# A change to a kernel

A Trainium2 kernel in raw Bass. Each change is traced through the code before it is run; then its result is given, and at the end why.

## The inputs

From the reference program:

~~~python
kernel_name = 'mk_gps_d1_gnn_r8_eb5b8d'
~~~

The reference program's inputs, by name, type and shape:

~~~text
x: float32 [6250, 256]
src: int32 [106250]
dst: int32 [106250]
L0_gnn_weight: float32 [256, 256]
L0_gnn_attn_l: float32 [4, 64]
L0_gnn_attn_r: float32 [4, 64]
L0_mix_Wqkv: float32 [256, 768]
L0_mix_Wproj: float32 [256, 256]
L0_mix_bproj: float32 [256]
L0_mix_ln_g: float32 [256]
L0_mix_ln_b: float32 [256]
L0_mix_Wg1: float32 [256, 64]
L0_mix_bg1: float32 [64]
L0_mix_Wg2: float32 [64, 256]
L0_mix_bg2: float32 [256]
L0_ffn_Wr: float32 [256, 8]
L0_ffn_br: float32 [8]
L0_ffn_ln_g: float32 [8, 256]
L0_ffn_ln_b: float32 [8, 256]
L0_ffn_W1: float32 [8, 256, 1024]
L0_ffn_b1: float32 [8, 1024]
L0_ffn_W2: float32 [8, 1024, 256]
L0_ffn_b2: float32 [8, 256]
~~~

## The kernel

This version passes the check below. Parts that the changes do not touch are left out, as marked.

~~~python
import concourse.bass as bass
from concourse import mybir
from contextlib import ExitStack
from collections import namedtuple
P = 128
N, C = 6250, 256
NT = 50
NP = NT * P
LAST = N // P
NK = C // P
HG, DG = 4, 64
DM = 32
GH = C // 4
NE, HID = 8, 1024
HJ = HID // 2
HC = HJ // P
FT = (2 * N + NE * (P - 1)) // P
ROW = C + 2 * HG
WM = C + ROW + GH
EPS = 1e-5
BIG = 3.0e38
Tile = namedtuple("Tile", "t u i")
def back(tile, lag):
    t, u = tile.t - lag, (tile.u - lag) % 2
    if isinstance(t, int) and not 0 <= t < NT:
        return None
    return Tile(t, u, tile.i + (tile.u - lag - u) // 2)
def sweep(eng, last_lag, step):
    lead = 2 * ((last_lag + 1) // 2)
    for s in range(lead):
        step(Tile(s, s % 2, s // 2))
    with eng.Fori(lead // 2, NT // 2) as i:
        for u in range(2):
            step(Tile(2 * i + u, u, i))
    for s in range(NT, NT + last_lag):
        step(Tile(s, s % 2, s // 2))
def done(tile):
    return tile.t + 3
def freed(tile):
    return tile.t + 1
def landed(tile, each=16):
    return tile.i * each + 2 * each
def left(tile, each=16):
    return tile.i * each + each
def gps_layer(nc, x, edges, wk, wqT, wv, wgnn, attn, wproj, bproj, vecs, wg1, bg1, wg2,
              wr, br, flng, flnb, w1, b1, w2, b2, out, xt_table, al_table, x4_table, xb_table):
    fp32, i32 = mybir.dt.float32, mybir.dt.int32
    ALU = mybir.AluOpType
    ACT = mybir.ActivationFunctionType
    AX = mybir.AxisListType
    ds = bass.ds
    with ExitStack() as ctx:
        def sb(name, shape, dt=fp32):
            return ctx.enter_context(nc.sbuf_tensor(name, shape, dt))
        R1 = sb("R1", [P, 2 * NK * NP])
        kT_all, v_all = R1[:, 0:NK * NP], R1[:, NK * NP:2 * NK * NP]
        w1_all = R1[:, 0:NE * NK * HID]
        w1_tile = R1[:, NE * NK * HID:(NE + 2) * NK * HID].rearrange("p (u c) -> p u c", u=2)
        R2 = sb("R2", [P, NE * NK * HID])
        xnT_all, hg_all = R2[:, 0:NK * NP], R2[:, NK * NP:NK * NP + NT * GH]
        w2_all = R2
        RA = sb("RA", [P, NK * WM + NK * C + 2 * C])
        wm = RA[:, 0:NK * WM].rearrange("p (k c) -> p k c", k=NK)
        wk_sb = RA[:, NK * WM:NK * (WM + C)].rearrange("p (k c) -> p k c", k=NK)
        attn_sb = RA[:, NK * (WM + C):NK * (WM + C) + 2 * C].rearrange("p (s c) -> p s c", s=2)
        b2_all = RA[:, 0:NE * C]
        R3 = sb("R3", [P, 5120])
        def pair(at, width):
            return R3[:, at:at + 2 * width].rearrange("p (u c) -> p u c", u=2)
        x_sb, xn, xnT, xt_sb = pair(0, C), pair(512, C), pair(1024, C), pair(1536, ROW)
        sg, og, x2, x4 = pair(2064, C), pair(2576, C), pair(3088, C), pair(3600, C)
        tmp, hgT, hgb, hgpre = pair(4112, DG), pair(4240, P), pair(4496, GH), pair(4624, GH)
        ek, ekT = sg, og
        ttb = R3[:, 1024:1024 + NE * P]
        rv, ohb, far = (R3[:, a:a + 4 * w].rearrange("p (b c) -> p b c", b=4) for a, w in ((0, 2 * FT), (1050, P), (1562, FT)))
        xs = R3[:, 0:C]
        hidT = R3[:, 512:512 + 2 * HID].rearrange("p (u c) -> p u c", u=2)
        xsT, yw, y1 = pair(2560, C), pair(3072, C), R3[:, 3584:3584 + C]
        wqT_sb = sb("wqT_sb", [P, NK, C])
        R4 = sb("R4", [P, 2 * NK * C])
        wproj_sb, m1 = (R4[:, j * NK * C:(j + 1) * NK * C].rearrange("p (k c) -> p k c", k=NK) for j in range(2))
        wg2_sb = sb("wg2_sb", [GH, C])
        bproj_sb, bg1_sb, br_sb = sb("bproj_sb", [P, C]), sb("bg1_sb", [P, GH]), sb("br_sb", [P, NE])
        vec = sb("vec", [P, 3, NK])
        wr_sb = sb("wr_sb", [P, NK, NE])
        flng_sb, flnb_sb = sb("flng_sb", [P, NK * NE]), sb("flnb_sb", [P, NK * NE])
        b1_sb = sb("b1_sb", [P, NE * 2 * HC])
        ident, ones, upper = sb("ident", [P, P]), sb("ones", [P, P]), sb("upper", [P, P])
        cols = sb("cols", [P, P])
        ctx_bd = sb("ctx_bd", [P, NK, P])
        edges_i = sb("edges_i", [P, NT * 2], i32)
        idx = sb("idx", [P, 4], i32)
        st, mv = sb("st", [P, 2, 6]), sb("mv", [P, 2, 2])
        va, rs, r2 = (sb(n, [P, 2, w]) for n, w in (("va", 3), ("rs", 3), ("r2", 1)))
        cexp = sb("cexp", [P, 3])
        kmax, nkmax = sb("kmax", [P, NK, NT]), sb("nkmax", [P, NK])
        ksum, kinv = sb("ksum", [P, NK * NT]), sb("kinv", [P, 2, NK])
        g2, lg, sm = sb("g2", [P, 2, HG]), sb("lg", [P, 2, 3 * HG]), sb("sm", [P, 2, 4])
        TE = NT * NE
        logits = wqT_sb[:, :, :].rearrange("p k c -> p (k c)")[:, 0:TE]
        work, chosen, oh0, oh1 = (R3[:, 2048 + j * TE:2048 + (j + 1) * TE] for j in range(4))
        oh = [oh0, oh1]
        pos = R3[:, 2048 + 4 * TE:2048 + 5 * TE + NE]
# ... lines 104 to 111 left out
        dummy = sb("dummy_row", [P, 1])
        zrow = sb("zrow", [P, C])
        bank = [ctx.enter_context(nc.psum_tensor(f"bank{b}", [P, 512], fp32)) for b in range(8)]
        at_start = {}
        def counts(prefix, names, start):
            made = [ctx.enter_context(nc.semaphore(f"{prefix}_{n}")) for n in names.split()]
            for s in made:
                at_start[id(s)] = (s, start)
            return made
        a_stats, a_mv, a_va, a_pow, a_r2, a_xn, a_tr, a_xnT, a_all, a_xb = counts(
            "a", "stats mv va pow r2 xn tr xnT all xb", 2)
        a_kmm, a_vmm, a_gmm, a_kc, a_vc, a_row, a_hg, a_gelu = counts(
            "a", "kmm vmm gmm kc vc row hg gelu", 2)
        k_exp, k_tr, k_cp, k_mm = counts("k", "exp tr cp mm", 2)
        b_omm, b_htr, b_hgT, b_gmm, b_sg, b_og, b_pmm = counts("b", "omm htr hgT gmm sg og pmm", 2)
        b_hgb, b_idx, b_al, b_lk, b_alpha, b_exp = counts("b", "hgb idx al lk alpha exp", 2)
        b_g0, b_g1, b_g2, b_gn, b_mix, b_x2, b_stats, b_mv = counts("b", "g0 g1 g2 gn mix x2 stats mv", 2)
# ... lines 129 to 135 left out
        a_tab = counts("a", "tab0 tab1", 32)
        b_x2o, b_x4o = counts("b", "x2o0 x2o1", 16), counts("b", "x4o0 x4o1", 16)
        b_gat, (f_gat, f_add) = counts("b", "gat0 gat1", 0), counts("f", "gat add", 0)
        (s_w, s_pool, s_half, s_lnb, s_bg, s_bgc, s_prep, s_kmax, s_csum, s_ctx, s_m1, s_m1c, s_w1, s_w2, s_b2,
         s_r, s_chosen, s_tot, s_ttb, s_pos, s_diff, s_exp, s_low, s_table, s_slots, s_dummy) = counts(
            "s", "w pool half lnb bg bgc prep kmax csum ctx m1 m1c w1 w2 b2 r chosen tot ttb pos diff exp low table slots dummy", 0)
        s_held = counts("s", "held_dve held_pe held_pool", 0)
        block = ctx.enter_context(nc.Block())
        x_t, out_t, xt_t, al_t, x4_t, xb_t = (a.rearrange("(t p) c -> t p c", p=P)
                                        for a in (x, out, xt_table, al_table, x4_table, xb_table))
        def tile_of(all_tokens, k, tile):
            return all_tokens[:, ds(tile.t * P + k * NP, P)]
        @block.sync
        def _(sp):
            for t, a in ((wm[:, :, 0:C], wv), (wm[:, :, C:2 * C], wgnn), (wm[:, :, C + ROW:WM], wg1),
                         (wk_sb, wk), (attn_sb, attn), (wqT_sb, wqT), (wproj_sb, wproj), (wg2_sb, wg2),
                         (bproj_sb, bproj), (bg1_sb, bg1), (br_sb, br), (vec, vecs), (wr_sb, wr),
                         (flng_sb, flng), (flnb_sb, flnb), (b1_sb, b1), (edges_i, edges)):
                sp.dma_start(t if isinstance(t, bass.AP) else t[:], a).then_inc(s_w, 16)
            def load_a(s):
                sp.lower_val(s.t), sp.lower_val(freed(s)), sp.lower_val(landed(s))
                if e := back(s, 0):
                    sp.wait_ge(a_xn, freed(e))
                    sp.wait_ge(a_xb, freed(e))
                    sp.dma_start(x_sb[:, e.u, :], x_t[e.t, :, :]).then_inc(a_in[e.u], 16)
                if e := back(s, 1):
                    sp.lower_val(done(e)), sp.lower_val(e.t)
                    sp.wait_ge(a_xb, done(e))
                    sp.dma_start(xb_t[e.t, :, :], x2[:, e.u, :]).then_inc(a_xbo[e.u], 16)
            sweep(sp, 1, load_a)
            def rows_b(s):
                sp.lower_val(s.t), sp.lower_val(freed(s)), sp.lower_val(s.i)
                if e := back(s, 0):
                    sp.wait_ge(b_x2, freed(e))
                    sp.dma_start(x_sb[:, e.u, :], xb_t[e.t, :, :]).then_inc(b_in[e.u], 16)
                if e := back(s, 2):
                    sp.lower_val(done(e)), sp.lower_val(e.t)
                    sp.wait_ge(b_x2, done(e))
                    sp.dma_start(out_t[e.t, :, :], x2[:, e.u, :]).then_inc(b_x2o[e.u], 16)
                if e := back(s, 5):
                    sp.lower_val(done(e)), sp.lower_val(e.t)
                    sp.wait_ge(b_x4, done(e))
                    sp.dma_start(x4_t[e.t, :, :], x4[:, e.u, :]).then_inc(b_x4o[e.u], 16)
            sp.wait_ge(a_xn, NT + 2)
            for u in range(2):
                sp.wait_ge(a_xbo[u], 16 * (NT // 2 + 1))
            sweep(sp, 5, rows_b)
            sp.wait_ge(s_ctx, 1)
            sp.dma_start(w1_all, w1).then_inc(s_w1, 16)
            sp.dma_start(b2_all, b2).then_inc(s_b2, 16)
            sp.wait_ge(b_omm, NT + 2)
            sp.wait_ge(b_hgb, NT + 2)
            sp.dma_start(w2_all[:, :], w2).then_inc(s_w2, 16)
            sp.dma_start(out[NP:NP + P, :], zrow[:, :]).then_inc(s_dummy, 16)
            sp.wait_ge(s_dummy, 16)
            sp.wait_ge(f_add, 16 * FT)
            for u in range(2):
                sp.wait_ge(b_x2o[u], 16 * (NT // 2 + 1))
                sp.wait_ge(b_x4o[u], 16 * (NT // 2 + 1))
        @block.gpsimd
        def _(pool):
# ... lines 197 to 216 left out
            def power(s, va_sem, s_out, freed_by):
                pool.wait_ge(va_sem, done(s))
                pool.wait_ge(freed_by, freed(s))
                nc.gpsimd.tensor_tensor(rs[:, s.u, :], va[:, s.u, :], cexp[:, :], ALU.pow).then_inc(s_out, 1)
            def step_a(s):
                if back(s, 0):
                    pool.wait_ge(a_r2, freed(s))
                    power(s, a_va, a_pow, a_xn)
                if e := back(s, 1):
                    pool.wait_ge(a_pow, done(e))
                    pool.wait_ge(a_hg, freed(e))
                    nc.gpsimd.tensor_tensor(r2[:, e.u, :], rs[:, e.u, 1:2], rs[:, e.u, 2:3], ALU.mult).then_inc(a_r2, 1)
                if back(s, 0):
                    pool.wait_ge(a_in[s.u], landed(s))
                    pool.wait_ge(a_xbo[s.u], left(s))
                    nc.gpsimd.tensor_tensor(x2[:, s.u, :], x_sb[:, s.u, :], bproj_sb[:, :], ALU.add).then_inc(a_xb, 1)
            sweep(pool, 1, step_a)
            pool.wait_ge(s_ctx, 1)
            pool.wait_ge(s_w, 17 * 16)
            for u in range(2):
                pool.wait_ge(a_tab[u], 32 * (NT // 2 + 1))
            def step_b(s):
                if e := back(s, 4):
                    power(e, b_va, b_rstd, b_r2)
                if back(s, 0):
                    u = s.u
                    pool.wait_ge(b_gn, freed(s))
                    nc.gpsimd.tensor_copy(idx[:, 2 * u:2 * u + 2], edges_i[:, ds(s.t * 2, 2)]).then_inc(b_idx, 1)
                    pool.wait_ge(b_idx, done(s))
                    pool.sem_inc(s_held[2], 1)
                    nc.gpsimd.indirect_dma_start(out=xt_sb[:, u, :], out_offset=None, in_=xt_table,
                                                 in_offset=bass.IndirectOffsetOnAxis(ap=idx[:, 2 * u:2 * u + 1], axis=0)
                                                 ).then_inc(b_gat[u], 16)
                    nc.gpsimd.indirect_dma_start(out=g2[:, u, :], out_offset=None, in_=al_table,
                                                 in_offset=bass.IndirectOffsetOnAxis(ap=idx[:, 2 * u + 1:2 * u + 2], axis=0)
                                                 ).then_inc(b_gat[u], 16)
# ... lines 253 to 288 left out
        @block.scalar
        def _(act):
            def step_a(s):
                if back(s, 0):
                    act.wait_ge(a_tr, done(s))
                    act.wait_ge(a_gmm, freed(s))
                    nc.scalar.copy(xnT[:, s.u, :], bank[s.u][:, 0:C]).then_inc(a_xnT, 1)
                if e := back(s, 1):
                    u = e.u
                    act.wait_ge(a_kmm, done(e))
                    nc.scalar.copy(kT_all.rearrange("p (k n) -> p k n", k=NK)[:, :, ds(e.t * P, P)],
                                   bank[2 + u][:, 0:C].rearrange("p (k n) -> p k n", k=NK)).then_inc(a_kc, 1)
                    act.wait_ge(a_vmm, done(e))
                    nc.scalar.copy(v_all[:, ds(e.t * C, C)], bank[4 + u][:, 0:C]).then_inc(a_vc, 1)
                if e := back(s, 0):
                    nc.scalar.copy(xnT_all.rearrange("p (k n) -> p k n", k=NK)[:, :, ds(e.t * P, P)],
                                   bank[e.u][:, 0:C].rearrange("p (k n) -> p k n", k=NK)).then_inc(a_all, 1)
                if e := back(s, 3):
                    u = e.u
                    act.wait_ge(a_row, done(e))
                    act.dma_start(xt_t[e.t, :, :], xt_sb[:, u, :]).then_inc(a_tab[u], 16)
                    act.dma_start(al_t[e.t, :, :], xt_sb[:, u, C:C + HG]).then_inc(a_tab[u], 16)
                    act.wait_ge(a_hg, done(e))
                    nc.scalar.activation(hg_all[:, ds(e.t * GH, GH)], hgpre[:, u, :], ACT.Gelu).then_inc(a_gelu, 1)
            sweep(act, 3, step_a)
            act.wait_ge(s_kmax, 3)
            def step_k(s):
                act.wait_ge(k_tr, freed(s))
                for f in range(NK):
                    last = nc.scalar.activation(ek[:, s.u, f * P:(f + 1) * P], tile_of(kT_all, f, s), ACT.Exp,
                                                bias=nkmax[:, f:f + 1], accum_out=ksum[:, ds(s.t + f * NT, 1)])
                last.then_inc(k_exp, 1)
            sweep(act, 0, step_k)
            act.wait_ge(s_m1, 1)
            nc.scalar.copy(m1[:, :, :].rearrange("p k c -> p (k c)"), bank[4][:, 0:NK * C]).then_inc(s_m1c, 1)
            act.wait_ge(a_gelu, NT + 2)
            act.wait_ge(s_half, 2)
            def step_b(s):
                if e := back(s, 8):
                    act.wait_ge(b_lmm, done(e))
                    nc.scalar.copy(logits[:, ds(e.t * NE, NE)], bank[6 + e.u][:, C:C + NE]).then_inc(b_lc, 1)
                if e := back(s, 2):
                    act.wait_ge(b_alpha, done(e))
                    act.wait_ge(b_gn, freed(e))
                    nc.scalar.activation(sm[:, e.u, :], lg[:, e.u, HG:2 * HG], ACT.Exp, bias=lg[:, e.u, 2 * HG:2 * HG + 1],
                                         accum_out=lg[:, e.u, 2 * HG + 1:2 * HG + 2]).then_inc(b_exp, 1)
                if e := back(s, 0):
                    act.wait_ge(b_htr, freed(e))
                    nc.scalar.copy(hgb[:, e.u, :], hg_all[:, ds(e.t * GH, GH)]).then_inc(b_hgb, 1)
                if e := back(s, 2):
                    act.wait_ge(b_exp, done(e))
                    act.wait_ge(b_x2, freed(e))
                    nc.scalar.activation(tmp[:, e.u, :], xt_sb[:, e.u, 0:DG], ACT.Copy, scale=sm[:, e.u, 0:1]).then_inc(b_g0, 1)
                if e := back(s, 2):
                    act.wait_ge(b_gmm, done(e))
                    act.wait_ge(b_og, freed(e))
                    for f in range(NK):
                        last = nc.scalar.activation(sg[:, e.u, f * P:(f + 1) * P], bank[2 + e.u][:, P * (f + 1):P * (f + 2)],
                                                    ACT.Tanh, bias=vec[:, 2, f:f + 1], scale=0.5)
                    last.then_inc(b_sg, 1)
                if e := back(s, 1):
                    act.wait_ge(b_htr, done(e))
                    act.wait_ge(b_gmm, freed(e))
                    nc.scalar.copy(hgT[0:GH, e.u, :], bank[2 + e.u][0:GH, 0:P]).then_inc(b_hgT, 1)
                if e := back(s, 6):
                    act.wait_ge(b_x3, done(e))
                    act.wait_ge(b_r2, done(e))
                    act.wait_ge(b_x4o[e.u], left(e))
                    nc.scalar.activation(x4[:, e.u, :], xn[:, e.u, :], ACT.Copy, scale=r2[:, e.u, :]).then_inc(b_x4, 1)
                    act.wait_ge(b_tr, done(e))
                    act.wait_ge(b_lmm, freed(e))
                    nc.scalar.copy(xnT[:, e.u, :], bank[6 + e.u][:, 0:C]).then_inc(b_xnT, 1)
# ... lines 361 to 364 left out
            def distance(i, b):
                act.wait_ge(t_mm, 4 * i + b + 1)
                nc.scalar.activation(far[:, b, :], cols[:, 0:FT], ACT.Abs, scale=-1.0,
                                     bias=tok[:, 12 + 2 * (b % 2), ds(2 * i + b // 2, 1)]).then_inc(t_far[b], 1)
            def weight(i, b):
                act.wait_ge(t_far[b], i + 2)
                nc.scalar.activation(rv[:, b, FT:2 * FT], far[:, b, :], ACT.Relu, scale=tok[:, 9 + b % 2, ds(2 * i + b // 2, 1)],
                                     bias=tok[:, 5 + b % 2, ds(2 * i + b // 2, 1)]).then_inc(t_w[b], 1)
# ... lines 373 to 380 left out
            def w1_chunk(t, u, e):
                if not (isinstance(t, int) and t < 2):
                    act.wait_ge(f_h, t)
                nc.scalar.copy(w1_tile[:, u, 0:HID], w1_all[:, ds(e * (NK * HID), HID)]).then_inc(f_w1[0], 1)
            def rows(t, u, e):
                act.wait_ge(f_x, t + 2)
                for k in range(NK):
                    last = nc.scalar.activation(xsT[:, u, k * P:(k + 1) * P], bank[0][:, k * P:(k + 1) * P], ACT.Identity,
                                                scale=flng_sb[:, ds(e + k * NE, 1)], bias=flnb_sb[:, ds(e + k * NE, 1)])
                last.then_inc(f_xe, 1)
            def gelu(t, u, e):
                act.wait_ge(f_h, t + 2)
                if not (isinstance(t, int) and t < 2):
                    act.wait_ge(f_y, t)
                for c in range(2 * HC):
                    last = nc.scalar.activation(hidT[:, u, c * P:(c + 1) * P], bank[4 + 2 * u + c // HC][:, ds(c % HC * P, P)],
                                                ACT.Gelu, bias=b1_sb[:, ds(e * (2 * HC) + c, 1)])
                last.then_inc(f_ge, 1)
            def expert(t):
                return act.value_load(te[0:1, ds(t, 1)], min_val=0, max_val=NE - 1)
            def step_f(t, u, last=False):
                if not last:
                    e = expert(t + 1)
                    w1_chunk(t + 1, 1 - u, e)
                    rows(t + 1, 1 - u, e)
                gelu(t, u, expert(t))
            act.wait_ge(s_w1, 16)
            w1_chunk(0, 0, expert(0))
            rows(0, 0, expert(0))
            step_f(0, 0)
            step_f(1, 1)
# ... lines 412 to 416 left out
        def _(dve):
            chained = [0]
            def link(ins):
                chained[0] += 1
                ins.then_inc(s_r, 1)
                dve.wait_ge(s_r, chained[0])
            dve.wait_ge(s_w, 17 * 16)
            dve.wait_ge(s_pool, 12)
            nc.vector.tensor_scalar(vec[:, 2, :], vec[:, 2, :], 0.5, None, ALU.mult).then_inc(s_half, 1)
            nc.vector.tensor_scalar(wproj_sb[:, :, :], wproj_sb[:, :, :], 0.5, None, ALU.mult).then_inc(s_half, 1)
            for k in range(NK):
                for s in range(2):
                    link(nc.vector.tensor_tensor(sg[:, 0, :], wm[:, k, C:2 * C], attn_sb[:, s, :], ALU.mult))
                    link(nc.vector.tensor_reduce(wm[:, k, 2 * C + s * HG:2 * C + (s + 1) * HG],
                                                 sg[:, 0, :].rearrange("p (h d) -> p h d", h=HG), AX.X, ALU.add))
            for k in range(NK):
                nc.vector.tensor_copy(R3[:, 512 + k * P:512 + (k + 1) * P],
                                      vec[:, 1, k:k + 1].to_broadcast([P, P])).then_inc(s_lnb, 1)
            dve.wait_ge(s_bg, 1)
            nc.vector.tensor_tensor(bg1_sb[:, :], bg1_sb[:, :], bank[0][:, 0:GH], ALU.add).then_inc(s_prep, 1)
            for k in range(NK):
                nc.vector.tensor_scalar(wm[:, k, C + ROW:WM], wm[:, k, C + ROW:WM], vec[:, 0, k:k + 1], None,
                                        ALU.mult).then_inc(s_prep, 1)
            dve.wait_ge(s_prep, 1 + NK)
            def variances(s, mv_sem, s_out):
                u = s.u
                dve.wait_ge(mv_sem, done(s))
                nc.vector.tensor_scalar(va[:, u, 0:2], mv[:, u, 1:2].to_broadcast([P, 2]), EPS, None, ALU.add)
                nc.vector.tensor_scalar(va[:, u, 2:3], mv[:, u, 1:2], 1.0 + EPS, EPS * EPS, ALU.mult, ALU.add
                                        ).then_inc(s_out, 1)
            def stats_a(s):
                u = s.u
                dve.wait_ge(a_in[u], landed(s))
                nc.vector.bn_stats(st[:, u, :], x_sb[:, u, :]).then_inc(a_stats, 1)
                dve.wait_ge(a_stats, done(s))
                dve.wait_ge(a_pow, freed(s))
                dve.sem_inc(s_held[0], 1)
                nc.vector.bn_aggr(mv[:, u, :], st[:, u, :]).then_inc(a_mv, 1)
                variances(s, a_mv, a_va)
            def norm_a(s):
# ... lines 457 to 459 left out
                nc.vector.tensor_scalar(xn[:, u, :], x_sb[:, u, :], mv[:, u, 0:1], rs[:, u, 0:1],
                                        ALU.subtract, ALU.mult).then_inc(a_xn, 1)
            def take_a(s):
                u = s.u
                dve.wait_ge(a_kc, done(s))
                nc.vector.tensor_reduce(kmax[:, :, ds(s.t, 1)],
                                        kT_all.rearrange("p (k n) -> p k n", k=NK)[:, :, ds(s.t * P, P)], AX.X, ALU.max)
                dve.wait_ge(a_gmm, done(s))
                dve.wait_ge(a_tab[u], left(s, 32))
                nc.vector.tensor_copy(xt_sb[:, u, :], bank[6 + u][:, 0:ROW]).then_inc(a_row, 1)
                dve.wait_ge(a_gelu, freed(s))
                dve.wait_ge(a_r2, done(s))
                nc.vector.scalar_tensor_tensor(out=hgpre[:, u, :], in0=bank[6 + u][:, ROW:ROW + GH], scalar=r2[:, u, :],
                                               in1=bg1_sb[:, :], op0=ALU.mult, op1=ALU.add).then_inc(a_hg, 1)
            def step_a(s):
                if e := back(s, 1):
                    norm_a(e)
                if back(s, 0):
                    stats_a(s)
                if e := back(s, 3):
                    take_a(e)
            sweep(dve, 3, step_a)
            kv = kT_all.rearrange("p (k n) -> p k n", k=NK)
            dve.wait_ge(a_hg, NT + 2)
            nc.vector.tensor_reduce(kmax[:, :, LAST:LAST + 1], kv[:, :, LAST * P:N], AX.X, ALU.max).then_inc(s_kmax, 1)
            dve.wait_ge(s_kmax, 1)
            nc.vector.tensor_reduce(nkmax[:, :], kmax[:, :, 0:LAST + 1], AX.X, ALU.max, negate=True).then_inc(s_kmax, 1)
            nc.vector.memset(kv[:, :, N:NP], -1e30).then_inc(s_kmax, 1)
            def step_k(s):
                dve.wait_ge(k_tr, done(s))
                dve.wait_ge(k_mm, freed(s))
                nc.vector.tensor_copy(ekT[:, s.u, :], bank[s.u][:, 0:C]).then_inc(k_cp, 1)
            sweep(dve, 0, step_k)
            dve.wait_ge(k_exp, NT + 2)
            link(nc.vector.tensor_reduce(kinv[:, 0, :], ksum[:, :].rearrange("p (k n) -> p k n", k=NK), AX.X, ALU.add))
            link(nc.vector.reciprocal(kinv[:, 1, :], kinv[:, 0, :]))
            dve.wait_ge(s_csum, 1)
            for f in range(NK):
                for h in range(P // DM):
                    r = slice(h * DM, (h + 1) * DM)
                    ins = nc.vector.tensor_scalar(ctx_bd[r, f, r], bank[2 + f][r, r], kinv[r, 1, f:f + 1], None, ALU.mult)
            ins.then_inc(s_ctx, 1)
            def mix_b(e):
                dve.wait_ge(b_pmm, done(e))
                dve.wait_ge(b_in[e.u], landed(e))
                nc.vector.tensor_tensor(x_sb[:, e.u, :], bank[4 + e.u][:, 0:C], x_sb[:, e.u, :], ALU.add).then_inc(b_mix, 1)
# ... lines 506 to 514 left out
            def stats_b(e):
                dve.wait_ge(b_x2, done(e))
                nc.vector.bn_stats(st[:, e.u, :], x2[:, e.u, :]).then_inc(b_stats, 1)
# ... lines 518 to 555 left out
            def step_b(s):
                e1, e2, e3, e5 = (back(s, lag) for lag in (1, 2, 3, 5))
                if e5:
                    norm_b(e5)
                if e3:
                    mix_b(e3)
                if e2:
                    head_b(e2, 1, b_g0, b_g1)
                if e3:
                    x2_b(e3)
                if e2:
                    head_b(e2, 2, b_g1, b_g2)
                    gate_b(e2)
                    head_b(e2, 3, b_g2, b_gn)
                if e3:
                    stats_b(e3)
                if e1:
                    alpha_b(e1)
                if e3:
                    aggr_b(e3)
                if e1:
                    leaky_b(e1)
                if e3:
                    variances(e3, b_mv, b_va)
                if e1:
                    most_b(e1)
# ... lines 582 to 590 left out
            TOK, M, D, DIFF, EXP, W, SLOT = 0, 1, 2, 3, 4, 5, 7
# ... lines 592 to 671 left out
            def w1_chunk(t, u):
                if not (isinstance(t, int) and t < 2):
                    dve.wait_ge(f_h, t)
                nc.vector.tensor_copy(w1_tile[:, u, HID:2 * HID], w1_all[:, ds(expert(t) * (NK * HID) + HID, HID)]
                                      ).then_inc(f_w1[1], 1)
# ... lines 677 to 684 left out
            def expert(t):
                return dve.value_load(te[0:1, ds(t, 1)], min_val=0, max_val=NE - 1)
# ... lines 687 to 698 left out
        def _(pe):
            pe.wait_ge(s_lnb, NK)
            for k in range(NK):
                mm = nc.tensor.matmul(bank[0][:, 0:GH], R3[:, 512 + k * P:512 + (k + 1) * P], wm[:, k, C + ROW:WM],
                                      start=(k == 0), stop=(k == NK - 1))
            mm.then_inc(s_bg, 1)
            pe.wait_ge(s_prep, 1 + NK)
            def turn(out, src, s_out):
                for k in range(NK):
                    mm = nc.tensor.transpose(out[:, k * P:(k + 1) * P], src[:, k * P:(k + 1) * P], ident[:, :])
                mm.then_inc(s_out, 1)
            def project_a(s):
                u = s.u
                pe.wait_ge(a_xnT, done(s))
                pe.wait_ge(a_kc, freed(s))
                for f in range(NK):
                    for k in range(NK):
                        mm = nc.tensor.matmul(bank[2 + u][:, f * P:(f + 1) * P], wk_sb[:, k, f * P:(f + 1) * P],
                                              xnT[:, u, k * P:(k + 1) * P], start=(k == 0), stop=(k == NK - 1))
                mm.then_inc(a_kmm, 1)
                pe.wait_ge(a_vc, freed(s))
                for k in range(NK):
                    mm = nc.tensor.matmul(bank[4 + u][:, 0:C], xnT[:, u, k * P:(k + 1) * P], wm[:, k, 0:C],
                                          start=(k == 0), stop=(k == NK - 1))
                mm.then_inc(a_vmm, 1)
                pe.wait_ge(a_hg, freed(s))
                for k in range(NK):
                    mm = nc.tensor.matmul(bank[6 + u][:, 0:ROW + GH], xnT[:, u, k * P:(k + 1) * P], wm[:, k, C:WM],
                                          start=(k == 0), stop=(k == NK - 1))
                mm.then_inc(a_gmm, 1)
            def step_a(s):
                if e := back(s, 0):
                    pe.wait_ge(a_xn, done(e))
                    pe.wait_ge(a_all, freed(e))
                    turn(bank[e.u], xn[:, e.u, :], a_tr)
                if e := back(s, 1):
                    project_a(e)
            sweep(pe, 1, step_a)
            def zeros(outs, **flags):
                for o in outs:
                    mm = nc.tensor.matmul(o, zrow[:, 0:P], zrow[:, 0:o.shape[1]], **flags)
                return mm
            def step_k(s):
                if e := back(s, 0):
                    pe.wait_ge(k_exp, done(e))
                    pe.wait_ge(k_cp, freed(e))
                    turn(bank[e.u], ek[:, e.u, :], k_tr)
                if e := back(s, 1):
                    pe.wait_ge(k_cp, done(e))
                    for f in range(NK):
                        mm = nc.tensor.matmul(bank[2 + f][:, 0:P], ekT[:, e.u, f * P:(f + 1) * P],
                                              v_all[:, ds(e.t * C + f * P, P)], start=False, stop=False)
                    mm.then_inc(k_mm, 1)
            pe.wait_ge(a_kc, NT + 2)
            sums = [bank[2][:, 0:P], bank[3][:, 0:P]]
            zeros(sums, start=True, stop=False)
            sweep(pe, 1, step_k)
            zeros(sums, start=False, stop=True).then_inc(s_csum, 1)
            pe.wait_ge(s_ctx, 1)
            for k in range(NK):
                for f in range(NK):
                    mm = nc.tensor.matmul(bank[4][:, k * C + f * P:k * C + (f + 1) * P], wqT_sb[:, f, k * P:(k + 1) * P],
# ... lines 761 to 823 left out
            def rows(t):
                pe.wait_ge(f_gat, 16 * t + 16)
                pe.wait_ge(f_xe, t + 1)
                turn(bank[0], xs, f_x)
# ... lines 828 to 866 left out
def kernel(x, src, dst, L0_gnn_weight, L0_gnn_attn_l, L0_gnn_attn_r, L0_mix_Wqkv, L0_mix_Wproj, L0_mix_bproj,
# ... lines 868 to 872 left out
    def chunks(w):
        w = np.asarray(w)
        return w.reshape(-1, P, w.shape[-1]).transpose(1, 0, 2)
    def rows(v):
        v = np.asarray(v).reshape(1, -1)
        return np.broadcast_to(v, (P, v.shape[1]))
    def columns(v):
        v = np.asarray(v)
        v = v.reshape(-1, NK, P).transpose(2, 1, 0)
        return v.reshape(P, -1)
    def tokens(a):
        padded = np.zeros(NP, np.asarray(a).dtype)
        padded[:N] = np.asarray(a)[:N]
        return padded.reshape(NT, P).T
# ... lines 887 to 889 left out
    attn = np.stack([np.asarray(L0_gnn_attn_l).reshape(-1), np.asarray(L0_gnn_attn_r).reshape(-1)])
    w1 = np.asarray(L0_ffn_W1).reshape(NE, NK, P, HID).transpose(2, 0, 1, 3).reshape(P, -1)
    w2 = np.asarray(L0_ffn_W2).reshape(NE, HID // P, P, C).transpose(2, 0, 1, 3).reshape(P, -1)
    vecs = np.stack([columns(v) for v in (L0_mix_ln_g, L0_mix_ln_b, L0_mix_bg2)], axis=1)
# ... lines 894 to 904 left out
    args = {k: nc.dram_tensor(k + "_in", a.shape, mybir.dt.from_np(a.dtype), kind="ExternalInput").ap()
            for k, a in arrays.items()}
    fp32 = mybir.dt.float32
    args["out"] = nc.dram_tensor("rows_out", (NP + P, C), fp32, kind="ExternalOutput").ap()
    for name, shape in (("xt_table", (NP, ROW)), ("al_table", (NP, HG)), ("x4_table", (NP, C)),
                        ("xb_table", (NP, C))):
        args[name] = nc.dram_tensor(name, shape, fp32, kind="Internal").ap()
# ... lines 912 to 915 left out
~~~

## The check

Each version is built for the chip and then run in the instruction-level simulator with its race detector on. The run must end, and the outputs must be finite and agree with the reference within bounds. A version can fail by a data race, a semaphore race, a deadlock, NaN or inf, wrong values, a read of memory that it has not written, or a refusal by the build. The simulator fills memory that was never written with NaN and refuses most reads of bytes that still belong to an earlier tile.

## Change 1, to the kernel above

~~~diff
--- before.py
+++ after.py
@@ -16,23 +16,23 @@
 HC = HJ // P
 FT = (2 * N + NE * (P - 1)) // P
 ROW = C + 2 * HG
-WM = C + ROW + GH
+WM = 2 * C + ROW + GH
 EPS = 1e-5
 BIG = 3.0e38
 Tile = namedtuple("Tile", "t u i")
-def back(tile, lag):
+def back(tile, lag, count=NT):
     t, u = tile.t - lag, (tile.u - lag) % 2
-    if isinstance(t, int) and not 0 <= t < NT:
+    if isinstance(t, int) and not 0 <= t < count:
         return None
     return Tile(t, u, tile.i + (tile.u - lag - u) // 2)
-def sweep(eng, last_lag, step):
+def sweep(eng, last_lag, step, count=NT):
     lead = 2 * ((last_lag + 1) // 2)
     for s in range(lead):
         step(Tile(s, s % 2, s // 2))
-    with eng.Fori(lead // 2, NT // 2) as i:
+    with eng.Fori(lead // 2, count // 2) as i:
         for u in range(2):
             step(Tile(2 * i + u, u, i))
-    for s in range(NT, NT + last_lag):
+    for s in range(count - count % 2, count + last_lag):
         step(Tile(s, s % 2, s // 2))
 def done(tile):
     return tile.t + 3
@@ -53,16 +53,15 @@
         def sb(name, shape, dt=fp32):
             return ctx.enter_context(nc.sbuf_tensor(name, shape, dt))
         R1 = sb("R1", [P, 2 * NK * NP])
-        kT_all, v_all = R1[:, 0:NK * NP], R1[:, NK * NP:2 * NK * NP]
+        kv_all = R1[:, :]
         w1_all = R1[:, 0:NE * NK * HID]
         w1_tile = R1[:, NE * NK * HID:(NE + 2) * NK * HID].rearrange("p (u c) -> p u c", u=2)
         R2 = sb("R2", [P, NE * NK * HID])
         xnT_all, hg_all = R2[:, 0:NK * NP], R2[:, NK * NP:NK * NP + NT * GH]
         w2_all = R2
-        RA = sb("RA", [P, NK * WM + NK * C + 2 * C])
+        RA = sb("RA", [P, NK * WM + 2 * C])
         wm = RA[:, 0:NK * WM].rearrange("p (k c) -> p k c", k=NK)
-        wk_sb = RA[:, NK * WM:NK * (WM + C)].rearrange("p (k c) -> p k c", k=NK)
-        attn_sb = RA[:, NK * (WM + C):NK * (WM + C) + 2 * C].rearrange("p (s c) -> p s c", s=2)
+        attn_sb = RA[:, NK * WM:NK * WM + 2 * C].rearrange("p (s c) -> p s c", s=2)
         b2_all = RA[:, 0:NE * C]
         R3 = sb("R3", [P, 5120])
         def pair(at, width):
@@ -70,7 +69,8 @@
         x_sb, xn, xnT, xt_sb = pair(0, C), pair(512, C), pair(1024, C), pair(1536, ROW)
         sg, og, x2, x4 = pair(2064, C), pair(2576, C), pair(3088, C), pair(3600, C)
         tmp, hgT, hgb, hgpre = pair(4112, DG), pair(4240, P), pair(4496, GH), pair(4624, GH)
-        ek, ekT = sg, og
+        kd, ek = pair(0, 2 * C), pair(2064, 2 * C)
+        k_most, k_row, k_wide = R3[:, 4752:4752 + C], R3[:, 1024:1024 + C], R3[:, 1280:1280 + C]
         ttb = R3[:, 1024:1024 + NE * P]
         rv, ohb, far = (R3[:, a:a + 4 * w].rearrange("p (b c) -> p b c", b=4) for a, w in ((0, 2 * FT), (1050, P), (1562, FT)))
         xs = R3[:, 0:C]
@@ -93,8 +93,7 @@
         st, mv = sb("st", [P, 2, 6]), sb("mv", [P, 2, 2])
         va, rs, r2 = (sb(n, [P, 2, w]) for n, w in (("va", 3), ("rs", 3), ("r2", 1)))
         cexp = sb("cexp", [P, 3])
-        kmax, nkmax = sb("kmax", [P, NK, NT]), sb("nkmax", [P, NK])
-        ksum, kinv = sb("ksum", [P, NK * NT]), sb("kinv", [P, 2, NK])
+        k_col, kinv = sb("k_col", [P, NK]), sb("kinv", [P, NK])
         g2, lg, sm = sb("g2", [P, 2, HG]), sb("lg", [P, 2, 3 * HG]), sb("sm", [P, 2, 4])
         TE = NT * NE
         logits = wqT_sb[:, :, :].rearrange("p k c -> p (k c)")[:, 0:TE]
@@ -120,9 +119,9 @@
             return made
         a_stats, a_mv, a_va, a_pow, a_r2, a_xn, a_tr, a_xnT, a_all, a_xb = counts(
             "a", "stats mv va pow r2 xn tr xnT all xb", 2)
-        a_kmm, a_vmm, a_gmm, a_kc, a_vc, a_row, a_hg, a_gelu = counts(
-            "a", "kmm vmm gmm kc vc row hg gelu", 2)
-        k_exp, k_tr, k_cp, k_mm = counts("k", "exp tr cp mm", 2)
+        a_kvmm, a_gmm, a_kvc, a_most, a_row, a_hg, a_gelu = counts(
+            "a", "kvmm gmm kvc most row hg gelu", 2)
+        k_sub, k_exp, k_mm = counts("k", "sub exp mm", 2)
         b_omm, b_htr, b_hgT, b_gmm, b_sg, b_og, b_pmm = counts("b", "omm htr hgT gmm sg og pmm", 2)
         b_hgb, b_idx, b_al, b_lk, b_alpha, b_exp = counts("b", "hgb idx al lk alpha exp", 2)
         b_g0, b_g1, b_g2, b_gn, b_mix, b_x2, b_stats, b_mv = counts("b", "g0 g1 g2 gn mix x2 stats mv", 2)
@@ -136,9 +135,9 @@
         a_tab = counts("a", "tab0 tab1", 32)
         b_x2o, b_x4o = counts("b", "x2o0 x2o1", 16), counts("b", "x4o0 x4o1", 16)
         b_gat, (f_gat, f_add) = counts("b", "gat0 gat1", 0), counts("f", "gat add", 0)
-        (s_w, s_pool, s_half, s_lnb, s_bg, s_bgc, s_prep, s_kmax, s_csum, s_ctx, s_m1, s_m1c, s_w1, s_w2, s_b2,
+        (s_w, s_wb, s_pool, s_half, s_lnb, s_bg, s_bgc, s_prep, s_pad, s_most, s_col, s_wide, s_krow, s_csum, s_ctx, s_m1, s_m1c, s_w1, s_w2, s_b2,
          s_r, s_chosen, s_tot, s_ttb, s_pos, s_diff, s_exp, s_low, s_table, s_slots, s_dummy) = counts(
-            "s", "w pool half lnb bg bgc prep kmax csum ctx m1 m1c w1 w2 b2 r chosen tot ttb pos diff exp low table slots dummy", 0)
+            "s", "w wb pool half lnb bg bgc prep pad most col wide krow csum ctx m1 m1c w1 w2 b2 r chosen tot ttb pos diff exp low table slots dummy", 0)
         s_held = counts("s", "held_dve held_pe held_pool", 0)
         block = ctx.enter_context(nc.Block())
         x_t, out_t, xt_t, al_t, x4_t, xb_t = (a.rearrange("(t p) c -> t p c", p=P)
@@ -147,10 +146,8 @@
             return all_tokens[:, ds(tile.t * P + k * NP, P)]
         @block.sync
         def _(sp):
-            for t, a in ((wm[:, :, 0:C], wv), (wm[:, :, C:2 * C], wgnn), (wm[:, :, C + ROW:WM], wg1),
-                         (wk_sb, wk), (attn_sb, attn), (wqT_sb, wqT), (wproj_sb, wproj), (wg2_sb, wg2),
-                         (bproj_sb, bproj), (bg1_sb, bg1), (br_sb, br), (vec, vecs), (wr_sb, wr),
-                         (flng_sb, flng), (flnb_sb, flnb), (b1_sb, b1), (edges_i, edges)):
+            for t, a in ((wm[:, :, 2 * C:3 * C], wgnn), (attn_sb, attn), (wm[:, :, 2 * C + ROW:WM], wg1), (vec, vecs),
+                         (bg1_sb, bg1), (wm[:, :, 0:C], wk), (wm[:, :, C:2 * C], wv), (bproj_sb, bproj)):
                 sp.dma_start(t if isinstance(t, bass.AP) else t[:], a).then_inc(s_w, 16)
             def load_a(s):
                 sp.lower_val(s.t), sp.lower_val(freed(s)), sp.lower_val(landed(s))
@@ -163,6 +160,9 @@
                     sp.wait_ge(a_xb, done(e))
                     sp.dma_start(xb_t[e.t, :, :], x2[:, e.u, :]).then_inc(a_xbo[e.u], 16)
             sweep(sp, 1, load_a)
+            for t, a in ((wqT_sb, wqT), (wproj_sb, wproj), (wg2_sb, wg2), (br_sb, br), (wr_sb, wr),
+                         (flng_sb, flng), (flnb_sb, flnb), (b1_sb, b1), (edges_i, edges)):
+                sp.dma_start(t if isinstance(t, bass.AP) else t[:], a).then_inc(s_wb, 16)
             def rows_b(s):
                 sp.lower_val(s.t), sp.lower_val(freed(s)), sp.lower_val(s.i)
                 if e := back(s, 0):
@@ -230,9 +230,17 @@
                     pool.wait_ge(a_in[s.u], landed(s))
                     pool.wait_ge(a_xbo[s.u], left(s))
                     nc.gpsimd.tensor_tensor(x2[:, s.u, :], x_sb[:, s.u, :], bproj_sb[:, :], ALU.add).then_inc(a_xb, 1)
+            pool.wait_ge(s_w, 8 * 16)
             sweep(pool, 1, step_a)
+            pool.wait_ge(a_kvc, NT + 2)
+            pool.wait_ge(a_most, LAST + 3)
+            last_k = kv_all[:, LAST * 2 * C:LAST * 2 * C + C]
+            nc.gpsimd.affine_select(out=last_k, in_=last_k, compare_op=ALU.is_gt, fill=-1e30, base=N - LAST * P,
+                                    pattern=[[0, C]], channel_multiplier=-1).then_inc(s_pad, 1)
+            for t in range(LAST + 1, NT):
+                nc.gpsimd.memset(kv_all[:, t * 2 * C:t * 2 * C + C], -1e30).then_inc(s_pad, 1)
             pool.wait_ge(s_ctx, 1)
-            pool.wait_ge(s_w, 17 * 16)
+            pool.wait_ge(s_wb, 9 * 16)
             for u in range(2):
                 pool.wait_ge(a_tab[u], 32 * (NT // 2 + 1))
             def step_b(s):
@@ -289,20 +297,6 @@
         @block.scalar
         def _(act):
             def step_a(s):
-                if back(s, 0):
-                    act.wait_ge(a_tr, done(s))
-                    act.wait_ge(a_gmm, freed(s))
-                    nc.scalar.copy(xnT[:, s.u, :], bank[s.u][:, 0:C]).then_inc(a_xnT, 1)
-                if e := back(s, 1):
-                    u = e.u
-                    act.wait_ge(a_kmm, done(e))
-                    nc.scalar.copy(kT_all.rearrange("p (k n) -> p k n", k=NK)[:, :, ds(e.t * P, P)],
-                                   bank[2 + u][:, 0:C].rearrange("p (k n) -> p k n", k=NK)).then_inc(a_kc, 1)
-                    act.wait_ge(a_vmm, done(e))
-                    nc.scalar.copy(v_all[:, ds(e.t * C, C)], bank[4 + u][:, 0:C]).then_inc(a_vc, 1)
-                if e := back(s, 0):
-                    nc.scalar.copy(xnT_all.rearrange("p (k n) -> p k n", k=NK)[:, :, ds(e.t * P, P)],
-                                   bank[e.u][:, 0:C].rearrange("p (k n) -> p k n", k=NK)).then_inc(a_all, 1)
                 if e := back(s, 3):
                     u = e.u
                     act.wait_ge(a_row, done(e))
@@ -310,15 +304,22 @@
                     act.dma_start(al_t[e.t, :, :], xt_sb[:, u, C:C + HG]).then_inc(a_tab[u], 16)
                     act.wait_ge(a_hg, done(e))
                     nc.scalar.activation(hg_all[:, ds(e.t * GH, GH)], hgpre[:, u, :], ACT.Gelu).then_inc(a_gelu, 1)
+                if back(s, 0):
+                    act.wait_ge(a_tr, done(s))
+                    act.wait_ge(a_gmm, freed(s))
+                    nc.scalar.copy(xnT[:, s.u, :], bank[s.u][:, 0:C]).then_inc(a_xnT, 1)
+                if e := back(s, 1):
+                    act.wait_ge(a_kvmm, done(e))
+                    nc.scalar.copy(kv_all[:, ds(e.t * (2 * C), 2 * C)], bank[2 + e.u][:, :]).then_inc(a_kvc, 1)
+                if e := back(s, 0):
+                    nc.scalar.copy(xnT_all.rearrange("p (k n) -> p k n", k=NK)[:, :, ds(e.t * P, P)],
+                                   bank[e.u][:, 0:C].rearrange("p (k n) -> p k n", k=NK)).then_inc(a_all, 1)
             sweep(act, 3, step_a)
-            act.wait_ge(s_kmax, 3)
             def step_k(s):
-                act.wait_ge(k_tr, freed(s))
-                for f in range(NK):
-                    last = nc.scalar.activation(ek[:, s.u, f * P:(f + 1) * P], tile_of(kT_all, f, s), ACT.Exp,
-                                                bias=nkmax[:, f:f + 1], accum_out=ksum[:, ds(s.t + f * NT, 1)])
-                last.then_inc(k_exp, 1)
-            sweep(act, 0, step_k)
+                act.wait_ge(k_sub, done(s))
+                act.wait_ge(k_mm, freed(s))
+                nc.scalar.activation(ek[:, s.u, :], kd[:, s.u, :], ACT.Exp).then_inc(k_exp, 1)
+            sweep(act, 0, step_k, NT // 2)
             act.wait_ge(s_m1, 1)
             nc.scalar.copy(m1[:, :, :].rearrange("p k c -> p (k c)"), bank[4][:, 0:NK * C]).then_inc(s_m1c, 1)
             act.wait_ge(a_gelu, NT + 2)
@@ -405,6 +406,7 @@
                     rows(t + 1, 1 - u, e)
                 gelu(t, u, expert(t))
             act.wait_ge(s_w1, 16)
+            act.wait_ge(s_wb, 9 * 16)
             w1_chunk(0, 0, expert(0))
             rows(0, 0, expert(0))
             step_f(0, 0)
@@ -420,14 +422,13 @@
                 chained[0] += 1
                 ins.then_inc(s_r, 1)
                 dve.wait_ge(s_r, chained[0])
-            dve.wait_ge(s_w, 17 * 16)
+            dve.wait_ge(s_w, 8 * 16)
             dve.wait_ge(s_pool, 12)
             nc.vector.tensor_scalar(vec[:, 2, :], vec[:, 2, :], 0.5, None, ALU.mult).then_inc(s_half, 1)
-            nc.vector.tensor_scalar(wproj_sb[:, :, :], wproj_sb[:, :, :], 0.5, None, ALU.mult).then_inc(s_half, 1)
             for k in range(NK):
                 for s in range(2):
-                    link(nc.vector.tensor_tensor(sg[:, 0, :], wm[:, k, C:2 * C], attn_sb[:, s, :], ALU.mult))
-                    link(nc.vector.tensor_reduce(wm[:, k, 2 * C + s * HG:2 * C + (s + 1) * HG],
+                    link(nc.vector.tensor_tensor(sg[:, 0, :], wm[:, k, 2 * C:3 * C], attn_sb[:, s, :], ALU.mult))
+                    link(nc.vector.tensor_reduce(wm[:, k, 3 * C + s * HG:3 * C + (s + 1) * HG],
                                                  sg[:, 0, :].rearrange("p (h d) -> p h d", h=HG), AX.X, ALU.add))
             for k in range(NK):
                 nc.vector.tensor_copy(R3[:, 512 + k * P:512 + (k + 1) * P],
@@ -435,7 +436,7 @@
             dve.wait_ge(s_bg, 1)
             nc.vector.tensor_tensor(bg1_sb[:, :], bg1_sb[:, :], bank[0][:, 0:GH], ALU.add).then_inc(s_prep, 1)
             for k in range(NK):
-                nc.vector.tensor_scalar(wm[:, k, C + ROW:WM], wm[:, k, C + ROW:WM], vec[:, 0, k:k + 1], None,
+                nc.vector.tensor_scalar(wm[:, k, 2 * C + ROW:WM], wm[:, k, 2 * C + ROW:WM], vec[:, 0, k:k + 1], None,
                                         ALU.mult).then_inc(s_prep, 1)
             dve.wait_ge(s_prep, 1 + NK)
             def variances(s, mv_sem, s_out):
@@ -444,6 +445,8 @@
                 nc.vector.tensor_scalar(va[:, u, 0:2], mv[:, u, 1:2].to_broadcast([P, 2]), EPS, None, ALU.add)
                 nc.vector.tensor_scalar(va[:, u, 2:3], mv[:, u, 1:2], 1.0 + EPS, EPS * EPS, ALU.mult, ALU.add
                                         ).then_inc(s_out, 1)
+            nc.vector.memset(k_most, -BIG).then_inc(s_most, 1)
+            dve.wait_ge(s_most, 1)
             def stats_a(s):
                 u = s.u
                 dve.wait_ge(a_in[u], landed(s))
@@ -461,9 +464,12 @@
                                         ALU.subtract, ALU.mult).then_inc(a_xn, 1)
             def take_a(s):
                 u = s.u
-                dve.wait_ge(a_kc, done(s))
-                nc.vector.tensor_reduce(kmax[:, :, ds(s.t, 1)],
-                                        kT_all.rearrange("p (k n) -> p k n", k=NK)[:, :, ds(s.t * P, P)], AX.X, ALU.max)
+                dve.wait_ge(a_kvc, done(s))
+                rows = P if not isinstance(s.t, int) else min(P, max(0, N - s.t * P))
+                if rows:
+                    dve.wait_ge(a_most, done(s) - 1)
+                    nc.vector.tensor_tensor(k_most[0:rows, :], k_most[0:rows, :], kv_all[0:rows, ds(s.t * (2 * C), C)],
+                                            ALU.max).then_inc(a_most, 1)
                 dve.wait_ge(a_gmm, done(s))
                 dve.wait_ge(a_tab[u], left(s, 32))
                 nc.vector.tensor_copy(xt_sb[:, u, :], bank[6 + u][:, 0:ROW]).then_inc(a_row, 1)
@@ -479,25 +485,31 @@
                 if e := back(s, 3):
                     take_a(e)
             sweep(dve, 3, step_a)
-            kv = kT_all.rearrange("p (k n) -> p k n", k=NK)
-            dve.wait_ge(a_hg, NT + 2)
-            nc.vector.tensor_reduce(kmax[:, :, LAST:LAST + 1], kv[:, :, LAST * P:N], AX.X, ALU.max).then_inc(s_kmax, 1)
-            dve.wait_ge(s_kmax, 1)
-            nc.vector.tensor_reduce(nkmax[:, :], kmax[:, :, 0:LAST + 1], AX.X, ALU.max, negate=True).then_inc(s_kmax, 1)
-            nc.vector.memset(kv[:, :, N:NP], -1e30).then_inc(s_kmax, 1)
+            dve.wait_ge(s_most, 2)
+            nc.vector.tensor_reduce(k_col[:, :], bank[0][:, 0:C].rearrange("p (k n) -> p k n", k=NK), AX.X, ALU.max
+                                    ).then_inc(s_col, 1)
+            dve.wait_ge(s_col, 1)
+            nc.vector.tensor_copy(k_wide.rearrange("p (k n) -> p k n", k=NK),
+                                  k_col[:, :].unsqueeze(2).to_broadcast([P, NK, P])).then_inc(s_wide, 1)
+            dve.wait_ge(s_krow, 1)
+            nc.vector.tensor_copy(k_row, bank[1][:, 0:C]).then_inc(s_krow, 1)
+            dve.wait_ge(s_krow, 2)
+            dve.wait_ge(s_pad, NT - LAST)
             def step_k(s):
-                dve.wait_ge(k_tr, done(s))
-                dve.wait_ge(k_mm, freed(s))
-                nc.vector.tensor_copy(ekT[:, s.u, :], bank[s.u][:, 0:C]).then_inc(k_cp, 1)
-            sweep(dve, 0, step_k)
-            dve.wait_ge(k_exp, NT + 2)
-            link(nc.vector.tensor_reduce(kinv[:, 0, :], ksum[:, :].rearrange("p (k n) -> p k n", k=NK), AX.X, ALU.add))
-            link(nc.vector.reciprocal(kinv[:, 1, :], kinv[:, 0, :]))
+                dve.wait_ge(k_exp, freed(s))
+                nc.vector.tensor_tensor(kd[:, s.u, :].rearrange("p (j c) -> p j c", j=2),
+                                        kv_all[:, ds(s.t * (4 * C), 4 * C)].rearrange("p (j c) -> p j c", j=2)[:, :, 0:C],
+                                        k_row.unsqueeze(1).to_broadcast([P, 2, C]), ALU.subtract).then_inc(k_sub, 1)
+            sweep(dve, 0, step_k, NT // 2)
+            dve.wait_ge(s_wb, 9 * 16)
+            nc.vector.tensor_scalar(wproj_sb[:, :, :], wproj_sb[:, :, :], 0.5, None, ALU.mult).then_inc(s_half, 1)
             dve.wait_ge(s_csum, 1)
+            for f in range(NK):
+                link(nc.vector.reciprocal(kinv[:, f:f + 1], bank[2 + f][:, P:P + 1]))
             for f in range(NK):
                 for h in range(P // DM):
                     r = slice(h * DM, (h + 1) * DM)
-                    ins = nc.vector.tensor_scalar(ctx_bd[r, f, r], bank[2 + f][r, r], kinv[r, 1, f:f + 1], None, ALU.mult)
+                    ins = nc.vector.tensor_scalar(ctx_bd[r, f, r], bank[2 + f][r, r], kinv[r, f:f + 1], None, ALU.mult)
             ins.then_inc(s_ctx, 1)
             def mix_b(e):
                 dve.wait_ge(b_pmm, done(e))
@@ -699,7 +711,7 @@
         def _(pe):
             pe.wait_ge(s_lnb, NK)
             for k in range(NK):
-                mm = nc.tensor.matmul(bank[0][:, 0:GH], R3[:, 512 + k * P:512 + (k + 1) * P], wm[:, k, C + ROW:WM],
+                mm = nc.tensor.matmul(bank[0][:, 0:GH], R3[:, 512 + k * P:512 + (k + 1) * P], wm[:, k, 2 * C + ROW:WM],
                                       start=(k == 0), stop=(k == NK - 1))
             mm.then_inc(s_bg, 1)
             pe.wait_ge(s_prep, 1 + NK)
@@ -710,20 +722,14 @@
             def project_a(s):
                 u = s.u
                 pe.wait_ge(a_xnT, done(s))
-                pe.wait_ge(a_kc, freed(s))
-                for f in range(NK):
-                    for k in range(NK):
-                        mm = nc.tensor.matmul(bank[2 + u][:, f * P:(f + 1) * P], wk_sb[:, k, f * P:(f + 1) * P],
-                                              xnT[:, u, k * P:(k + 1) * P], start=(k == 0), stop=(k == NK - 1))
-                mm.then_inc(a_kmm, 1)
-                pe.wait_ge(a_vc, freed(s))
+                pe.wait_ge(a_kvc, freed(s))
                 for k in range(NK):
-                    mm = nc.tensor.matmul(bank[4 + u][:, 0:C], xnT[:, u, k * P:(k + 1) * P], wm[:, k, 0:C],
+                    mm = nc.tensor.matmul(bank[2 + u][:, :], xnT[:, u, k * P:(k + 1) * P], wm[:, k, 0:2 * C],
                                           start=(k == 0), stop=(k == NK - 1))
-                mm.then_inc(a_vmm, 1)
+                mm.then_inc(a_kvmm, 1)
                 pe.wait_ge(a_hg, freed(s))
                 for k in range(NK):
-                    mm = nc.tensor.matmul(bank[6 + u][:, 0:ROW + GH], xnT[:, u, k * P:(k + 1) * P], wm[:, k, C:WM],
+                    mm = nc.tensor.matmul(bank[6 + u][:, 0:ROW + GH], xnT[:, u, k * P:(k + 1) * P], wm[:, k, 2 * C:WM],
                                           start=(k == 0), stop=(k == NK - 1))
                 mm.then_inc(a_gmm, 1)
             def step_a(s):
@@ -738,22 +744,26 @@
                 for o in outs:
                     mm = nc.tensor.matmul(o, zrow[:, 0:P], zrow[:, 0:o.shape[1]], **flags)
                 return mm
+            pe.wait_ge(a_most, LAST + 3)
+            pe.wait_ge(a_all, NT + 2)
+            turn(bank[0], k_most, s_most)
+            pe.wait_ge(s_wide, 1)
+            turn(bank[1], k_wide, s_krow)
             def step_k(s):
-                if e := back(s, 0):
-                    pe.wait_ge(k_exp, done(e))
-                    pe.wait_ge(k_cp, freed(e))
-                    turn(bank[e.u], ek[:, e.u, :], k_tr)
-                if e := back(s, 1):
-                    pe.wait_ge(k_cp, done(e))
+                pe.wait_ge(k_exp, done(s))
+                for j in range(2):
                     for f in range(NK):
-                        mm = nc.tensor.matmul(bank[2 + f][:, 0:P], ekT[:, e.u, f * P:(f + 1) * P],
-                                              v_all[:, ds(e.t * C + f * P, P)], start=False, stop=False)
-                    mm.then_inc(k_mm, 1)
-            pe.wait_ge(a_kc, NT + 2)
-            sums = [bank[2][:, 0:P], bank[3][:, 0:P]]
+                        e = ek[:, s.u, j * C + f * P:j * C + (f + 1) * P]
+                        nc.tensor.matmul(bank[2 + f][:, 0:P], e, kv_all[:, ds(s.t * (4 * C) + (2 * j + 1) * C + f * P, P)],
+                                         start=False, stop=False)
+                        mm = nc.tensor.matmul(bank[2 + f][:, P:P + 1], e, ones[:, 0:1], start=False, stop=False)
+                mm.then_inc(k_mm, 1)
+            pe.wait_ge(a_kvc, NT + 2)
+            sums = [bank[2][:, 0:P + 1], bank[3][:, 0:P + 1]]
             zeros(sums, start=True, stop=False)
-            sweep(pe, 1, step_k)
+            sweep(pe, 0, step_k, NT // 2)
             zeros(sums, start=False, stop=True).then_inc(s_csum, 1)
+            pe.wait_ge(s_wb, 9 * 16)
             pe.wait_ge(s_ctx, 1)
             for k in range(NK):
                 for f in range(NK):
~~~

### Trace

1. The diff, hunk by hunk.
- Constants and helpers: `WM = 2 * C + ROW + GH`; `back` and `sweep` take `count`; the tail starts at `count - count % 2`.
- R1 becomes `kv_all`. RA drops `wk_sb`, and `attn_sb` moves.
- R3: `kd = pair(0, 2 * C)`, `ek = pair(2064, 2 * C)`, `k_most` at 4752, `k_row` at 1024, `k_wide` at 1280. `k_col` and `kinv` replace `kmax`, `nkmax`, `ksum`.
- Semaphores: `a_kvmm`, `a_kvc`, `a_most`, `k_sub`, `s_wb`, `s_pad`, `s_most`, `s_col`, `s_wide`, `s_krow` are new.
- SP: 8 weight DMAs on `s_w`, then `load_a`, then 9 on `s_wb`. `rows_b` and the waits before it are untouched.
- Pool: wait on `s_w`; padding by `affine_select` and `memset`; wait on `s_wb`.
- ACT: `step_a` is reordered with one k/v copy; `step_k` is one Exp over two tiles; wait on `s_wb` before w1.
- DVE: new columns of `wm`, running `k_most`, column maximum, broadcast, `kd` subtraction, `kinv` from PSUM.
- PE: one k/v matmul into banks 2 and 3, two turns into banks 0 and 1, untransposed `ek` products and a ones column.

2. Does the odd sweep miss or repeat a tile? `NT // 2` = 25 and `last_lag` = 0 give lead 0. `Fori(0, 12)` runs t = 0..23 and the tail `range(24, 25)` runs t = 24 as `Tile(24, 0, 12)`. For count 50 the tail is still `range(50, ...)`. Nothing is missed.

3. Sizes. WM = 512 + 264 + 64 = 840. RA is 1680 + 512 = 2192 elements, and the old one was 2*584 + 512 + 512 = 2192. `k_most` ends at 5008 of 5120. `kv_all` needs 50*512 = 25600, exactly R1. The k/v matmul fills 512 fp32, one 2 KiB bank; the third product fills 328 columns. All fit.

4. `k_most` counts: `a_most` starts at 2 and tile t waits for t + 2. Trip 0 passes at 2, tile 24 needs 26, and tile 48 needs 50 and leaves 51. `LAST` = 48, so Pool and PE wait for `LAST + 3` = 51. Tiles 47, 48 and 49 of `take_a` are static in the tail (s = 50, 51, 52), giving rows 128, 106 and 0. The 106 agrees with 6250 - 6144.

5. Padding: `base` = 106 with multiplier -1 keeps partitions p < 106 and fills the rest with -1e30; the `memset` covers tile 49. `s_pad` reaches 2, and DVE waits for `NT - LAST` = 2. Pool first waits for `a_kvc` 52 (the writers) and `a_most` 51 (the readers). Both operands are SBUF, which GpSimd may touch. The padded rows give exp = 0, so they add nothing.

6. Maximum row: `s_most` goes 1 (DVE memset), then 2 (PE turn), with DVE waiting for each in turn. `turn(bank[0], k_most)` puts channels on partitions, the reduce yields `k_col`, `k_wide` repeats it, and `turn(bank[1], k_wide)` gives every partition the row. PE waits for `a_all` 52 before it overwrites banks 0 and 1. `k_wide` and `k_row` cover old `xnT`; its PE readers precede the turn behind `s_most`, and the Trainium skill (the TensorE page) states that matmuls complete in program order. Closed by `dve.wait_ge(s_most, 2)`.

7. Accumulation: `zeros(sums, start=True...)` sets columns 0..128 of banks 2 and 3, after `a_kvc` 52. The later matmuls use `start=False`. By the Trainium skill's PSUM page those bits make them add, and no other start occurs in those banks during the sweep. The ones column gives the sum per channel, read after `s_csum`. Sound.

8. Ring of `kd` and `ek`: `k_exp` starts at 2. `kd` trip 0 waits for 1, trip 2 waits for 3, which the Exp of trip 0 raises. ACT waits for `k_sub` done and `k_mm` freed, and PE waits for `k_exp` done. Among these three engines the ring is ordered.

9. Who else touches R3[:, 0:1024]? `kd` slot 0 covers 0..511, which is all of `x_sb` (both halves). Slot 1 covers 512..1023, which is `xn`. For earlier users, Pool's reads of `x_sb` precede the padding that raises `s_pad`, and PE's reads of `xn` precede `a_tr`, `a_xnT` and the later `a_kvc`. The past side closes.

10. What about later users? SP, after its 9 `s_wb` DMAs, runs `sp.wait_ge(a_xn, NT + 2)` and `sp.wait_ge(a_xbo[u], 16 * (NT // 2 + 1))`, then `sweep(sp, 5, rows_b)`. At s = 0: `sp.wait_ge(b_x2, freed(e))` asks for 1, and `b_x2` starts at 2, so it passes. The DMA `x_sb[:, 0, :] <- xb_t[0]` goes out. At s = 1 it asks for 2 and passes, writing `x_sb[:, 1, :]`. At s = 2 it asks for 3 and stops.

11. Does any of those waits imply that the k phase is over? `a_xn` 52 is reached when the last normalisation of phase A ends, and `a_xbo` when the last x2 store lands. Neither depends on `k_sub`, `k_exp` or `s_ctx`. SP's `sp.wait_ge(s_ctx, 1)` stands after the whole `rows_b` sweep. Before the change, `ek` and `ekT` lived in `sg` and `og`, so loading `x_sb` this early was harmless.

12. Does DVE wait for those loads? `step_k` waits only for `k_exp`; the lines before it wait for `s_most`, `s_col`, `s_krow` and `s_pad`. `b_in` is first awaited in `mix_b`, in phase B. So DVE's writes to `kd[:, 0, :]` (trips 0, 2, ..., 24) and ACT's Exp reads of it are unordered with the two DMA writes to columns 0..255 and 256..511. No line closes this.

13. Consequence in values: if the loads land first, `kd` overwrites tiles 0 and 1 of the residual rows before `mix_b` adds them; if they land mid-sweep, the Exp may read x rows instead. Both would give wrong rows, but the unordered pair exists first.

14. Other places, briefly. `wproj_sb` is scaled after `s_wb` 144; 9*16 = 144 matches the nine DMAs, and 8*16 matches the first list. `s_half` still reaches 2 before ACT's phase B. The moved ACT block in `step_a` waits on tile t-3 values that DVE raises from earlier PE work, so no cycle appears. `norm_a` is partly left out and decides nothing here.

15. Weighing: counts, padding, PSUM groups and space hold. The one fault is the alias of `kd` over `x_sb` against SP's early `rows_b` loads, unordered on every schedule. It is met during the k sweep, before any output can be compared. The forecast is a data race report in SBUF between the DMA into `x_sb` and the accesses to `kd`; wrong values would come only behind it.

Verdict before the run: it fails with a data race (chance of passing: 4 in 100).

### Result

The version failed with a data race.

~~~text
RaceCondition: Single-core race (core 0)
WRITE(R3) without proper synchronization with prior op WRITE(R3) that updates b_in0 to 32, but this WRITE only waited on b_in0 >= 0. The prior op is SDMA packets on HWDGE queue of SP (qSPDynamicHW) engines 0,1,2,3,4,5,6,7,8,9,10,11,12,13,14,15 (#117 on engine 0).
Prior Instruction I-126 :  SP DMACopy wait:S[b_x2]>=1 out=[dt.float32@R3_set:[[5120, 128], [1, 256]]] in=[dt.float32@xb_table_set:[[256, 128], [1, 256]]] queue=qSPDynamicHW mode=Copy oob_is_err=True cce_op=AluOpType.bypass single_packet=False ant_dge_precooked=True  update:S[b_in0]+=16
Current Instruction I-1990 : DVE TensorTensor out=[dt.float32@R3_set:[[5120, 128], [1, 512]]] in=[dt.float32@R1_set:R[DVE_tmp_1995][[25600, 128], [512, 2], [1, 256]], dt.float32@R3_set+1024:[[5120, 128], [0, 2], [1, 256]]] op=AluOpType.subtract  update:S[k_sub]++1
~~~

## Trying a fix

Steps 10 to 12 found it: I-126 is the first `x_sb` load (`b_in0` to 32), I-1990 the `kd` subtraction, waiting on no `b_in0`. SP must wait until the last Exp has read `kd`: `k_exp` at 25 + 2; `k_sub` would leave that read open.

~~~diff
--- before.py
+++ after.py
@@ -180,4 +180,5 @@
             for u in range(2):
                 sp.wait_ge(a_xbo[u], 16 * (NT // 2 + 1))
+            sp.wait_ge(k_exp, NT // 2 + 2)
             sweep(sp, 5, rows_b)
             sp.wait_ge(s_ctx, 1)
~~~

At `k_exp` 27 all 25 Exps have finished, and each waited for its `kd` write through `k_sub`, so both loads come after every access to `kd`. No deadlock appears: the k sweep needs only DVE, ACT, PE and Pool's padding, and the `s_wb` DMAs are issued before the new wait. No space or count changes. `ek` over `sg` and `og` is closed by `s_csum` for DVE and `s_m1` for ACT. Left-out phase B lines remain the risk. Chance of passing: 85 in 100.

The patched version passed the check.

The pass confirms that the race is gone with the loads behind `k_exp` 27; the patched version was not run on a chip. The patch cures the fault and orders no more than the alias needs: slot 0 is read until trip 24. It gives up the overlap of the first two loads with the k sweep. Moving `sp.wait_ge(s_ctx, 1)` above `rows_b` would, by the code, mend it too, later than needed (not run).

## Why change 1 failed

A buffer may take over columns only if every later writer is ordered after the buffer's last use. The rule comes from the code and the message. Before the change the k sweep used `sg` and `og`, which no early load writes. The Trainium skill (the overview) calls unsynchronised access to the same memory a real hazard, so a run on a chip could give wrong rows, depending on when the loads land (not run).

The trace in hindsight. Steps 9 to 12 decided it, and they hold. Step 1 is wrong that `attn_sb` moves: it starts at column 2 * (584 + 256) = 1680 before and 2 * 840 = 1680 after, and only its expression changes; nothing turns on it. Recounted: 1680 + 512 = 2192, 6250 - 6144 = 106, `a_most` 51, `s_pad` 2, eight and nine DMAs, wait values 1, 2, 3. The patched version keeps the counts, padding, maximum row and PSUM sums, and it passed in the simulator. Step 13's wrong values were not run.

To carry over. When a scratch buffer is re-aliased onto a region that a later phase prefetches, find that phase's first loads and check, with each semaphore's start value, whether the waits before them really put them behind the last use of the scratch.
